# A change to a kernel

A Trainium2 kernel in raw Bass. Each change is traced through the code before it is run; then its result is given, and at the end why.

## The inputs

From the reference program:

~~~python
kernel_name = 'mk_gnn_ffn_d1_gnn_r8_ab3d14'
~~~

The reference program's inputs, by name, type and shape:

~~~text
x: float32 [12500, 256]
src: int32 [212500]
dst: int32 [212500]
L0_gnn_W: float32 [256, 256]
L0_gnn_att_src: float32 [4, 64]
L0_gnn_att_dst: float32 [4, 64]
L0_gnn_bias: float32 [256]
L0_gnn_ln_gamma: float32 [256]
L0_gnn_ln_beta: float32 [256]
L0_ffn_Wr: float32 [256, 8]
L0_ffn_br: float32 [8]
L0_ffn_W1: float32 [8, 256, 512]
L0_ffn_b1: float32 [8, 512]
L0_ffn_W2: float32 [8, 512, 256]
L0_ffn_b2: float32 [8, 256]
L0_ffn_gamma: float32 [256]
L0_ffn_beta: float32 [256]
~~~

## The kernel

This version passes the check below. Parts that the changes do not touch are left out, as marked.

~~~python
from contextlib import ExitStack
import math
import concourse.bass as bass
from concourse import mybir
F32 = mybir.dt.float32
BF16 = mybir.dt.bfloat16
I16 = mybir.dt.int16
I32 = mybir.dt.int32
U32 = mybir.dt.uint32
ALU = mybir.AluOpType
ACT = mybir.ActivationFunctionType
X = mybir.AxisListType.X
P = 128
TILES = 14
EARLY = 10
ACT_TILES = 4
CHUNK = TILES * P
GATHERS = TILES - 1
X_BATCH = 3
X_LAG = 5
X_SLOT = GATHERS // X_BATCH * X_BATCH
WALK = 5
RING = 4
ROWS_RING = 4
PAIR_RING = 4
TOP16 = (1 << 15) - 1
NEG_SLOPE, LN_EPS, DEN_EPS = 0.2, 1e-5, 1e-16
ROOT_SEED = 1597463007.0
BIG = 1e30
CAPACITY_FACTOR = 1.25
GROUP = 512
def sure_rounds(chunks):
    return ((chunks | RING - 1) - 3) // RING
def sizes(N, E):
    chunks = -(-E // CHUNK)
    sure = sure_rounds(chunks)
    steps = chunks + N // P + 1
    steps = max(0, -(-(steps - 3 - sure * RING) // (RING * WALK))) * RING * WALK + sure * RING + 3
    blocks = -(-(N + P) // (2 * P)) * 2
    groups = -(-N // GROUP)
    return chunks, steps, blocks, groups
class At:
    def __init__(self, k, mul, off):
        self.k, self.mul, self.off = k, mul, off
    def number(self, lead=0):
        return self.k * self.mul + (self.off + lead)
    def slot(self, lead=0, ring=None):
        return (self.off + lead) % (ring or self.mul)
    def landed(self, dmas, lead=0, ring=None):
        ring = ring or self.mul
        return self.k * (16 * dmas * (self.mul // ring)) + 16 * dmas * ((self.off + lead) // ring + 1)
class Ticks:
    def __init__(self, sem, names, back):
        self.sem, self.names, self.back, self.at = sem, names.split(), back, 0
        assert len(set(self.names)) == len(self.names)
    def mark(self, name, ins):
        assert self.names[self.at % len(self.names)] == name, (name, self.names[self.at % len(self.names)])
        self.at += 1
        ins.then_inc(self.sem, 1)
    def value(self, name, at, lead=0):
        n = len(self.names)
        return at.k * (n * at.mul) + ((at.off + lead + self.back) * n + self.names.index(name) + 1)
    def wait(self, eng, name, at, lead=0):
        eng.wait_ge(self.sem, self.value(name, at, lead))
    def skip(self, eng, names, at):
        i = self.names.index(names[0])
        assert self.names[i:i + len(names)] == list(names) and self.at % len(self.names) == i
        eng.wait_ge(self.sem, self.value(names[0], at) - 1)
        eng.sem_inc(self.sem, len(names))
        self.at += len(names)
    def credit(self, eng, ahead=(), rounds=0):
        full = self.back - (rounds or bool(ahead))
        self.at = self.names.index(ahead[0]) if ahead else 0
        eng.sem_inc(self.sem, len(self.names) * full + self.at)
    def rest(self, eng, ahead, then=None):
        n, a = self.names.index(then[0]) if then else len(self.names), self.at
        assert self.names[a - len(ahead):a] == list(ahead)
        if a < n:
            eng.wait_ge(self.sem, len(self.names) * (self.back - 1) + a)
            eng.sem_inc(self.sem, n - a)
        self.at = n if then else 0
def build(nc, x, src_t, dst, W, att_src, att_dst, g_bias, g_gamma, g_beta, Wr, br, W1, b1, W2, b2,
          f_gamma, f_beta, out, N, E):
    D = x.shape[1]
    H, C = att_src.shape
    NE, _, F = W1.shape
    KD, KF = D // P, F // P
    chunks, STEPS, BLOCKS, GROUPS = sizes(N, E)
    SURE = sure_rounds(chunks)
    HC1 = H * (C + 1)
    ONE, AS, AD = HC1, HC1 + 1, HC1 + 1 + H
    TW = AD + H
    R5 = 1 + H
    SR = R5 * TILES
    SHIFT, HAS = HC1, HC1 + H
    AW = HAS + 1
    SCHED = 256
    assert N + 2 * P <= TOP16
    assert STEPS + 8 <= SCHED and SR <= P and D == H * C
    QB = GROUP // P
    PAIRS = BLOCKS // 2
    PAIR = 2 * P
    LOADED = PAIRS // PAIR_RING * PAIR_RING + 3
    SCHED_AT = (3 * PAIR_RING, 9 * PAIR_RING, 11 * PAIR_RING)
    assert PAIRS >= 12 * PAIR_RING and LOADED * 2 <= BLOCKS + ROWS_RING - 1
    QL = -(-(N - (GROUPS - 1) * GROUP) // P)
    XO_ROWS = (GROUPS + 1) * GROUP
    X_ROUNDS = (3 * PAIRS // 2 - 5) // RING
    X_CHUNKS = X_ROUNDS * RING + 6
    assert 0 < X_ROUNDS < SURE and X_CHUNKS <= chunks and X_CHUNKS <= 3 * PAIRS // 2 + 2
    with ExitStack() as ctx:
        def sb(name, shape, dt=F32):
            return ctx.enter_context(nc.sbuf_tensor(name, shape, dt))
        def sem(name):
            return ctx.enter_context(nc.semaphore(name))
        bank = [ctx.enter_context(nc.psum_tensor(f"bank{i}", [P, 512], F32)) for i in range(8)]
        table = nc.dram_tensor("table", [BLOCKS * P, TW], F32, kind="Internal").ap()
        dst16 = nc.dram_tensor("dst16", [chunks * CHUNK], I16, kind="Internal").ap()
        x_src = nc.dram_tensor("x_src", [X_CHUNKS * P, D], F32, kind="Internal").ap()
        x_mid = nc.dram_tensor("x_mid", [XO_ROWS, D], F32, kind="Internal").ap()
# ... lines 121 to 183 left out
        acc = sb("acc", [P, AW])
        carry = sb("carry", [1, AW])
        r_t = sb("r_t", [1, 1])
        r_m = sb("r_m", [1, 2, H])
        r_d = sb("r_d", [1, 2 * H])
        r_f = sb("r_f", [1, 2 * H])
        r_c = sb("r_c", [1, HC1])
        zs = sb("zs", [P, H])
        ws = sb("ws", [P, H])
        selfm = sb("selfm", [P, HC1])
        mpen = sb("mpen", [P, RING])
        rden = sb("rden", [P, H])
        o = sb("o", [P, D])
        st2 = sb("st2", [P, 6])
        mv2 = sb("mv2", [P, 2])
        ln2 = sb("ln2", [P, 4])
        m_lhs = sb("m_lhs", [P, 2])
        x_o = sb("x_o", [P, 2, D + 2])
        zrow = sb("zrow", [1, D + 1])
        zcol = sb("zcol", [P, KD])
        wr_sb = sb("wr_sb", [P, KD, NE])
        rt = sb("rt", [1, 16, NE])
        top_i = sb("top_i", [1, NE], U32)
        top_ii = sb("top_ii", [1, NE], I32)
        wtop = sb("wtop", [P, 2])
        b1_sb = sb("b1_sb", [P, 2, KF])
        b2_sb = sb("b2_sb", [P, 2, D])
        b2_w = sb("b2_w", [P, D])
        fst = sb("fst", [P, QB, 6])
        fmv = sb("fmv", [P, QB, 2])
        ft = sb("ft", [P, QB])
        fv = sb("fv", [P, QB])
        fh = sb("fh", [P, QB])
        fq = sb("fq", [P, QB])
        flat_msg = msg[:, :, :, :].rearrange("p a t c -> p (a t c)")
        flat_rows = rows[:, :, :, :].rearrange("p a t c -> p (a t c)")
        flat_oh = oh[:, :, :, :].rearrange("p a t n -> p (a t n)")
        def part(flat, at, *shape):
            names = "abcd"[:len(shape)]
            assert at + math.prod(shape) <= flat.shape[1]
            return flat[:, at:at + math.prod(shape)].rearrange(
                f"p ({' '.join(names)}) -> p {' '.join(names)}", **dict(zip(names, shape)))
        n_in, n_row, n_xT = PAIR_RING * 2 * D, PAIR_RING * 2 * TW, 4 * KD * P
        x_in = part(flat_msg, 0, PAIR_RING, 2, D)
        row_out = part(flat_msg, n_in, PAIR_RING, 2, TW)
        xT = part(flat_msg, n_in + n_row, 2, 2, KD, P)
        w_att = part(flat_msg, n_in + n_row + n_xT, KD, 2, D)
        hT = part(flat_msg, 0, 2 * KF, GROUP)
        fxn = part(flat_msg, 2 * TILES * HC1 - 2 * QB * D, 2, QB, D)
        assert 2 * TILES * HC1 - 2 * QB * D >= max(TILES * HC1, 2 * KF * GROUP)
        slot_size, n_w = TILES * TW, 2 * KD * F
        EP = chunks * TILES
        wide = flat_rows[:, 0:EP].bitcast(I32)
        x_idx = flat_oh[:, 0:X_CHUNKS * TILES].bitcast(I32)
        assert 2 * EP <= GATHERS * TW
        x_parts = [slice(i, min(i + X_BATCH, X_CHUNKS)) for i in range(0, X_CHUNKS, X_BATCH)]
        x_ring = X_SLOT * (RING - 1) // X_BATCH
        narrow = flat_rows[:, EP:2 * EP].bitcast(I16)[:, 0:EP]
        fx = part(flat_rows, 0, 3, QB, D)
        w1_sb = part(flat_rows, slot_size, 2, KD, F)
        w2_sb = part(flat_rows, slot_size + n_w, 2, KF, D)
        fo = part(flat_rows, slot_size + 2 * n_w, 2, QB, D)
        fxT = part(flat_rows, 3 * slot_size, 2, KD, GROUP)
        assert 3 * QB * D <= slot_size and slot_size + 2 * n_w + 2 * QB * D <= 3 * slot_size
        s_w = sem("s_w")
        s_att = sem("s_att")
        s_aff = sem("s_aff")
        s_x = [sem(f"s_x{i}") for i in range(PAIR_RING)]
        s_tab = [sem(f"s_tab{i}") for i in range(PAIR_RING)]
        s_pad = sem("s_pad")
        s_sched = sem("s_sched")
        s_wide = sem("s_wide")
        s_narrow = sem("s_narrow")
        s_dst16 = sem("s_dst16")
        s_idx = [sem(f"s_idx{i}") for i in range(RING)]
        s_dst = [sem(f"s_dst{i}") for i in range(2)]
        s_rows = [sem(f"s_rows{i}") for i in range(RING)]
        s_win = [sem(f"s_win{i}") for i in range(RING)]
        s_xidx = sem("s_xidx")
        s_xrow = [sem(f"s_xrow{i}") for i in range(x_ring)]
        s_xsrc = [sem(f"s_xsrc{i}") for i in range(x_ring)]
        s_xdone = sem("s_xdone")
        s_xe = [sem(f"s_xe{i}") for i in range(2)]
        s_mid = sem("s_mid")
        s_fwr = sem("s_fwr")
        s_fw1 = [[sem(f"s_fw1_{i}_{half}") for half in range(2)] for i in range(2)]
        s_fb1 = sem("s_fb1")
        s_fw2 = sem("s_fw2")
        s_fx = [sem(f"s_fx{i}") for i in range(3)]
        s_stored = sem("s_stored")
        s_const = sem("s_const")
        s_pool = sem("s_pool")
        s_setup = sem("s_setup")
        s_once = sem("s_once")
        s_exp = sem("s_exp")
        s_nested = sem("s_nested")
        s_granted = sem("s_granted")
        s_dve_held = sem("s_dve_held")
        s_sp_held = sem("s_sp_held")
        s_turn = sem("s_turn")
        p1_pe = Ticks(sem("p1_pe"), "T* R0 R1", 4)
        p1_dve = Ticks(sem("p1_dve"), "xT* stats* mv*", 4)
        p1_act = Ticks(sem("p1_act"), "row0 lg0 row1 lg1 ln* rstd*", 4)
        MSGS = [f"msg{i}" for i in range((TILES - ACT_TILES) // 2)]
        dve2 = Ticks(sem("dve2"), """
            EDGE_V self_z ZE self_l LE SEL* D MASK* DMIN self_d LAST_HI* LAST_R* LAST_MID* MPEN* LAST_LO* st_m msg0 mv_m msg1 msg2 msg3 msg4
            wcur^ newseg^ node^ pen^ NODE_V* RUNMAX^ NOHAS* LASTMAX^ MTILE* r_t ohT0^ r_sc MNODE* r_mn AD* r_d1 r_d MAXSELF* ohT^ ZN*
            accshift SHIFT* mergedshift HI* REST* MID* merged0 merged1 LO* merged2 merged3 den rden
            biased0 biased1 biased2 biased3 st xstat mv gam xvar normed xmid""", 6)
        FIRST_ROW = 6
        act2 = Ticks(sem("act2"), """oh_b* we we_act msgs0 asrc^ msgs acc oh* carry rexp carried xrow xT wself selfm ln2 y2 lhs ln1 y1 xln xrstd""", 6)
        pe2 = Ticks(sem("pe2"), "nodemax* agg lT^ xrow xT lastT^ turned^ expand* half router carry", 6)
        sp2 = Ticks(sem("sp2"), "stored", 6)
        fin = At(0, 1, 0)
        fin_dve = Ticks(sem("fin_dve"), "st_m mv_m", 0)
        fin_act = Ticks(sem("fin_act"), "ln2 y2 lhs", 0)
        ROOT = "v vh seed sq0 t0 r0 sq1 t1 r1 sq2 t2 rstd".split()
        DVE3_A = ["st", "mv"] + ROOT + ["xn", "xT"]
        ROOT2 = [n + "'" for n in ROOT]
        HID = [f"h{i}" for i in range(2 * KF)]
        dve3 = Ticks(sem("dve3"), " ".join(DVE3_A) + " res b2 st2 mv2 " + " ".join(ROOT2) + " gam normed out", 2)
        act3 = Ticks(sem("act3"), " ".join(HID), 2)
        pe3 = Ticks(sem("pe3"), " ".join(HID) + " half xT out", 2)
        sp3 = Ticks(sem("sp3"), "stored", 3)
        psX = [bank[i][:, :].rearrange("p (b k n) -> p b k n", b=2, k=KD) for i in (0, 1)]
        psH = [bank[i][:, 0:D + 2 * H] for i in (2, 3, 6, 7)]
        psW = bank[4][:, 0:D + 2 * H]
        psS = bank[5]
        psT, psR, psM = bank[0][0:SR, 0:P], bank[0][:, P:P + SR], bank[0][:, P + SR:P + 4 * SR]
        psO = [bank[i][:, :].bitcast(BF16)[:, 0:TILES // 2 * P] for i in (1, 2)]
        psE = bank[3][:, 0:3 * 2 * H * TILES]
        psA = bank[4][:, 0:HC1]
        psC, psZ = bank[5][0:1, 0:AW], bank[7][0:1, 0:D + 1]
        psXT = [bank[5][:, 320:320 + P], bank[6][:, 328:328 + P]]
        psXR = bank[6][:, 64:64 + D + H]
        psV = bank[6][:, 0:TILES * H].rearrange("p (t h) -> p t h", h=H)
        psF = [bank[i][:, :] for i in (0, 1)]
        psU = [bank[i][:, :] for i in (2, 3, 4, 5)]
        psY = [bank[i][:, :].rearrange("p (q d) -> p q d", d=D) for i in (6, 7)]
        N_ATT = 3
        N_WX = N_ATT + 1
        N_LOWS = N_WX + 9
        N_DIAG = N_LOWS + 1 + 2 * 9 + 4
        N_SETUP = N_DIAG + 2
        N_MEAN = N_SETUP + 1 + 2
        N_EXP = [N_MEAN + 4, N_MEAN + 13, N_MEAN + 20]
        N_PICKED = N_EXP[2] - 1
        N_TOP = N_EXP[2] + 3
        N_EXPERT = N_TOP + 5
        WTOP = 9
        pads = [(r, min(P, XO_ROWS - r)) for r in range(N, XO_ROWS, P)]
        block = ctx.enter_context(nc.Block())
        def row(v):
            return v.rearrange("(a d) -> a d", a=1)
        def head_cols(ap):
            return ap.rearrange("p (h c) -> p h c", h=H)
        def over(ap, n):
            return ap.unsqueeze(len(ap.shape)).to_broadcast([*ap.shape, n])
        def hold(eng, counted):
            eng.sem_inc(counted, 1)
        def four(k, step, hi):
            for j in range(RING):
                step(At(k, RING, j + 1), -2, hi)
        def far_rounds(eng, total, step, long=False):
            with eng.If(total > SURE * RING + 3):
                with eng.Fori(SURE, (STEPS - 3) // RING, WALK) as far:
                    with eng.If(far * RING + 3 < total):
                        with nc.Fori(far, far + WALK, engines=[eng.engine], hint_back_edge=long) as k:
                            with eng.If(k * RING + 3 < total):
                                four(k, step, 2)
                        hold(eng, s_nested)
        def walk(eng, total, step, long=False):
            for j in range(-4, 1):
                step(At(0, RING, j), -j, 5)
            with nc.Fori(0, X_ROUNDS, engines=[eng.engine], hint_back_edge=long) as k:
                four(k, step, 5)
            hold(eng, s_nested)
            with nc.Fori(X_ROUNDS, SURE, engines=[eng.engine], hint_back_edge=long) as k:
                four(k, step, 2)
            hold(eng, s_nested)
            far_rounds(eng, total, step, long)
        def among(lo, hi):
            return [lo <= lag <= hi for lag in (-2, -1, 0, 1, 2, 3, 4, 5)]
        def behind(total):
            return [At(total // RING, RING, j) for j in (1, 2, 3)]
        def each_pair(begin, end):
            return [At(p // PAIR_RING, PAIR_RING, p % PAIR_RING) for p in range(begin, end)]
        def pair_ahead(c):
            return (c - 2) * 2 // 3
        def stage(c):
            c %= x_ring * X_BATCH
            return (c // X_SLOT + 1) * slot_size + c % X_SLOT * D
        def x_rows_out(part):
            return (x_src.rearrange("(q i) d -> q (i d)", i=X_CHUNKS)[:, part.start * D:part.stop * D],
                    flat_rows[:, bass.ds(stage(part.start), (part.stop - part.start) * D)])
        def stored_x(eng):
            eng.wait_ge(s_xdone, 1)
            hold(eng, s_nested)
        def rows_landed(at, lead, hi):
            if hi > 2:
                return at.landed(GATHERS, lead)
            return at.landed(TILES, lead) - 16 * len(range(at.slot(lead), X_ROUNDS * RING + 4, RING))
        def steps_to_run(eng):
            eng.wait_ge(s_setup, N_SETUP)
            return eng.value_load(tot_i[0:1, 0:1], min_val=SURE * RING + 3, max_val=STEPS)
        @block.sync
        def _(sp):
            sp.dma_start(wx[:, :, 0:D], W.rearrange("(k p) n -> p k n", p=P)).then_inc(s_w, 16)
            def load_pair(at, lead):
                sp.dma_start(x_in[:, at.slot(lead), :, :],
                             x[bass.ds(at.number(lead) * PAIR, PAIR), :].rearrange("(p b) d -> p b d", b=2))\
                  .then_inc(s_x[at.slot(lead)], 16)
            for b in range(3):
                load_pair(At(0, PAIR_RING, 0), b)
            sp.wait_ge(s_setup, 1)
            sp.dma_start(first[:, 0:chunks],
                         dst[0:chunks * CHUNK].rearrange("(a c e) -> a c e", a=1, e=CHUNK)[:, :, 0],
                         allow_slow_non_contiguous=True).then_inc(s_sched, 16)
            for i, v in enumerate((g_bias, g_gamma, g_beta)):
                sp.dma_start(g_aff[:, i, :], row(v).to_broadcast([P, D])).then_inc(s_aff, 16)
            sp.dma_start(wr_sb[:, :, :], Wr.rearrange("(k p) e -> p k e", p=P)).then_inc(s_fwr, 16)
            sp.dma_start(rt[:, 0, :], row(br)).then_inc(s_fwr, 16)
            for i, v in enumerate((f_gamma, f_beta)):
                sp.dma_start(f_aff[:, i, :], row(v).to_broadcast([P, D])).then_inc(s_fwr, 16)
            def store_pair(at, lead):
                p1_act.wait(sp, "lg1", at, lead)
                hold(sp, s_sp_held)
                sp.dma_start(table[bass.ds(at.number(lead) * PAIR, PAIR), :].rearrange("(p b) c -> p b c", b=2),
                             row_out[:, at.slot(lead), :, :]).then_inc(s_tab[at.slot(lead)], 16)
            def store_x(i):
                landed = sum(p.stop - p.start for p in x_parts[i % x_ring:i + 1:x_ring])
                sp.wait_ge(s_xrow[i % x_ring], 16 * landed)
                hold(sp, s_sp_held)
                sp.dma_start(*x_rows_out(x_parts[i])).then_inc(s_xsrc[i % x_ring], 16)
            def pair(at, more, stores=True):
                if more:
                    p1_pe.wait(sp, "T*", at, -2)
                    hold(sp, s_sp_held)
                    p1_dve.wait(sp, "stats*", at, -2)
                    hold(sp, s_sp_held)
                    load_pair(at, 3)
                if stores:
                    store_pair(at, -1)
                for i, p in enumerate(x_parts):
                    if pair_ahead(p.stop - 1) + X_LAG == at.number():
                        store_x(i)
            def pairs(begin, end):
                for at in each_pair(begin, end):
                    pair(at, True)
            def load_edges(at):
                slot = at.slot(1)
                c = sp.value_load(step_tab[0:1, 1, bass.ds(at.number(5), 1)], min_val=0, max_val=chunks - 1)
                sp.dma_start(idx[slot][:, :], src_t[bass.ds(c * P, P), :]).then_inc(s_idx[slot], 16)
            def load_dst(slot, c):
                sp.dma_start(dst_s[:, slot, :], dst16.rearrange("(t o e) -> t o e", o=1, e=P)
                             [bass.ds(c * TILES, TILES), :, :].to_broadcast([TILES, R5, P])).then_inc(s_dst[slot], 16)
                sp.dma_start(dst_b[:, slot, :], dst16.rearrange("(a e) -> a e", e=CHUNK)
                             [bass.ds(c, 1), :].to_broadcast([P, CHUNK])).then_inc(s_dst[slot], 16)
            def load_window(at, lead):
                slot = at.slot(lead)
                w = sp.value_load(step_tab[0:1, 0, bass.ds(at.number(lead), 1)], min_val=0, max_val=N)
                sp.dma_start(tab_w[:, slot, :], table[bass.ds(w, P), :]).then_inc(s_win[slot], 16)
                sp.dma_start(x_w[:, slot, :], x[bass.ds(w, P), :]).then_inc(s_win[slot], 16)
            def load_x(slot, c):
                sp.dma_start(xe[:, slot, :], x_src[bass.ds(c * P, P), :]).then_inc(s_xe[slot], 16)
            def step(at, lo, hi):
                before, prev, own, ahead, far, to_row, to_turn, to_load = among(lo, hi)
                if to_load:
                    dve2.wait(sp, "xstat", at, -1)
# ... lines 453 to 515 left out
            def load_group(at, lead):
                sp.dma_start(fx[:, at.slot(lead), :, :],
                             x_mid[bass.ds(at.number(lead) * GROUP, GROUP), :].rearrange("(q p) d -> p q d", p=P))\
                  .then_inc(s_fx[at.slot(lead)], 16)
# ... lines 520 to 576 left out
        def _(pool):
# ... lines 578 to 588 left out
            pool.memset(acc[:, :], 1.0).then_inc(s_pool, 1)
            pool.memset(carry[:, :], 0.0).then_inc(s_pool, 1)
            pool.memset(mask[:, :], 0.0).then_inc(s_pool, 1)
            pool.memset(x_o[:, :, :], 0.0).then_inc(s_pool, 1)
            pool.memset(turn[:, :], 0.0)
            pool.memset(rows[:, :, GATHERS, :], 1.0).then_inc(s_pool, 1)
            def gather_x(c):
                i, r = divmod(c, X_BATCH)
                if r == 0 and i >= x_ring:
                    pool.wait_ge(s_xsrc[i % x_ring], 16 * (i // x_ring))
                    hold(pool, s_granted)
                if c > 1:
                    p1_pe.wait(pool, "T*", each_pair(pair_ahead(c), PAIRS)[0])
                pool.indirect_dma_start(flat_rows[:, bass.ds(stage(c), D)], None, x,
                                        bass.IndirectOffsetOnAxis(ap=x_idx[:, c * TILES + GATHERS:(c + 1) * TILES], axis=0),
                                        bounds_check=None, oob_is_err=False).then_inc(s_xrow[i % x_ring], 16)
# ... lines 605 to 626 left out
                    hold(pool, s_granted)
                    dve2.wait(pool, MSGS[-1], at, -3)
                    hold(pool, s_granted)
                if repeated and cell == 0:
                    pool.wait_ge(s_turn, at.k * (2 * RING) + 2 * (at.off - SURE * RING))
                    hold(pool, s_granted)
                if not first_row:
                    pe2.wait(pool, "expand*", at, -3)
                if repeated:
                    pool.tensor_tensor(turn[:, cell:cell + 1], turn[:, 2:3], turn[:, 2:3], ALU.add).then_inc(s_turn, 1)
                n_tiles = GATHERS if hi > 2 else TILES
                for t in range(n_tiles):
                    if t == FIRST_ROW:
                        if not first_row:
                            pe2.wait(pool, "lT^", at, -2)
                        if repeated:
                            pool.tensor_tensor(turn[:, cell + 1:cell + 2], turn[:, 2:3], turn[:, 2:3], ALU.add).then_inc(s_turn, 1)
                    pool.indirect_dma_start(rows[:, slot, t, :], None, table,
                                            bass.IndirectOffsetOnAxis(ap=idx[slot][:, t:t + 1], axis=0),
                                            bounds_check=None, oob_is_err=False).then_inc(s_rows[slot], 16)
            for n in range(-4, SURE * RING + 1):
                first_steps = n < X_ROUNDS * RING + 3
                gather(At(0, RING, n), -n if n < 1 else -2, 5 if first_steps else 2)
            pool.sem_inc(s_turn, 2)
            far_rounds(pool, total, lambda at, lo, hi: gather(at, lo, hi, repeated=True))
            gather(behind(total)[0], -2, 1, repeated=True, cell=3)
        @block.tensor
        def _(pe):
            pe.wait_ge(s_const, 6)
            pe.wait_ge(s_w, 16)
            for k in range(KD):
                pe.matmul(psW[:, 0:D], ones[:, :], wx[:, k, 0:D], start=(k == 0), stop=(k == KD - 1))
            p1_pe.credit(pe, ahead=["T*"])
            def transpose_pair(at, lead):
                pe.wait_ge(s_x[at.slot(lead)], at.landed(1, lead))
                p1_dve.wait(pe, "xT*", at, lead - 3)
                for b in range(2):
                    for k in range(KD):
                        mm = pe.transpose(psX[(at.off + lead) % 2][:, b, k, :],
                                          x_in[:, at.slot(lead), b, k * P:(k + 1) * P], ident[:, :])
                p1_pe.mark("T*", mm)
            transpose_pair(At(0, PAIR_RING, 0), 0)
            p1_pe.rest(pe, ["T*"])
            pe.wait_ge(s_setup, N_ATT)
            for k in range(KD):
                mm = pe.matmul(psW[:, D:], ones[:, :], wx[:, k, D:], start=(k == 0), stop=(k == KD - 1))
            mm.then_inc(s_once, 1)
            pe.wait_ge(s_setup, N_WX)
            def pair(at, more):
                if more:
                    transpose_pair(at, 1)
                else:
                    p1_pe.skip(pe, ["T*"], at)
                p1_dve.wait(pe, "xT*", at, -1)
                for b in range(2):
                    p1_act.wait(pe, ("lg0", "lg1")[b], at, -2)
                    for k in range(KD):
                        mm = pe.matmul(psH[at.off % 2 * 2 + b], xT[:, at.off % 2, b, k, :], wx[:, k, :],
                                       start=(k == 0), stop=(k == KD - 1))
                    p1_pe.mark(("R0", "R1")[b], mm)
            def pairs(begin, end):
                with pe.Fori(begin // PAIR_RING, end // PAIR_RING) as k:
                    for j in range(PAIR_RING):
                        pair(At(k, PAIR_RING, j), True)
            pairs(0, SCHED_AT[0])
            pe.wait_ge(s_setup, N_LOWS)
            pe.matmul(psS[:, 0:256], ones[0:1, :], lows[0:1, 1, :], start=True, stop=True)
            pe.matmul(psS[:, 256:512], ones[0:1, :], lows[0:1, 2, :], start=True, stop=True).then_inc(s_once, 1)
            pairs(SCHED_AT[0], SCHED_AT[1])
            pe.wait_ge(s_setup, N_DIAG)
            for i in range(2):
                for half in range(2):
                    mm = pe.matmul(psS[:, i * SCHED + half * P:i * SCHED + (half + 1) * P], ones[:, :], s_diag[:, i, half, :],
                                   start=True, stop=True)
            mm.then_inc(s_once, 1)
            pairs(SCHED_AT[1], PAIRS // PAIR_RING * PAIR_RING)
            for at in each_pair(PAIRS // PAIR_RING * PAIR_RING, PAIRS):
                pair(at, at.number() < PAIRS - 1)
            p1_act.wait(pe, "lg1", each_pair(PAIRS - 1, PAIRS)[0])
            pe.matmul(bank[7][0:1, 0:D], zeros[:, 0:1], zeros[:, :], start=True, stop=False, skip_group_check=True)
            pe.matmul(bank[7][0:1, D:D + 1], zeros[:, 0:1], zeros[:, 0:1], start=False, stop=False,
                      skip_group_check=True)
            pe.matmul(psC[:, 0:D], zeros[:, 0:1], zeros[:, :], start=True, stop=True)
            pe.matmul(psC[:, D:], zeros[:, 0:1], zeros[:, 0:AW - D], start=True, stop=True)
            pe2.credit(pe, rounds=4)
            total = steps_to_run(pe)
            def step(at, lo, hi):
                s, q = at.slot(0, 2), at.slot(-1, 2)
                before, prev, own, ahead, far, to_row, to_turn, to_load = among(lo, hi)
                def sums(tiles, of, lead, name):
                    for t in tiles:
                        if t == TILES - ACT_TILES:
                            act2.wait(pe, "msgs0", at, lead)
                        elif t == TILES - ACT_TILES // 2:
                            act2.wait(pe, "msgs", at, lead)
                        elif t % 2 == 0 and t // 2 < len(MSGS):
                            dve2.wait(pe, MSGS[t // 2], at, lead)
                        mm = pe.matmul(psA, oh[:, of, t, :], msg[:, of, t, :], start=(t == 0), stop=(t == TILES - 1))
                    pe2.mark(name, mm)
                if ahead:
                    dve2.wait(pe, "LAST_LO*", at)
                    act2.wait(pe, "oh_b*", at)
                    for t in range(TILES):
                        mm = pe.matmul(psM[:, t * 3 * R5:(t + 1) * 3 * R5], oh_b[:, t, :],
                                       last_p[:, t, :, :].rearrange("p a r -> p (a r)"), start=True, stop=True)
                    pe2.mark("nodemax*", mm)
                else:
                    pe2.skip(pe, ["nodemax*"], at)
                if prev:
                    act2.wait(pe, "selfm", at, -1)
                    pe.matmul(psA, ident[:, :], selfm[:, :], start=False, stop=False)
                    sums(range(EARLY, TILES), q, -1, "agg")
                else:
                    pe2.skip(pe, ["agg"], at)
                if far:
                    act2.wait(pe, "asrc^", at)
                    pe2.mark("lT^", pe.matmul(psT, asrc[:, :], ident[:, :], start=True, stop=True))
                else:
                    pe2.skip(pe, ["lT^"], at)
                if to_row:
                    dve2.wait(pe, MSGS[-1], at)
                    act2.wait(pe, "xT", at, -1)
                    for k in range(KD):
                        mm = pe.matmul(psXR, xeT[:, k, :], wx[:, k, 0:D + H], start=(k == 0), stop=(k == KD - 1))
                    pe2.mark("xrow", mm)
                else:
                    pe2.skip(pe, ["xrow"], at)
                if to_turn:
                    pe.wait_ge(s_xe[at.slot(4, 2)], at.landed(1, 4, 2))
                    dve2.wait(pe, MSGS[-1], at)
                    act2.wait(pe, "carry", at)
                    act2.wait(pe, "xT", at, -1)
                    for k in range(KD):
                        mm = pe.transpose(psXT[k], xe[:, at.slot(4, 2), k * P:(k + 1) * P], ident[:, :])
                    pe2.mark("xT", mm)
                else:
                    pe2.skip(pe, ["xT"], at)
                if far:
                    dve2.wait(pe, "LASTMAX^", at)
                    pe2.mark("lastT^", pe.matmul(psR, lastmax[:, :], ident[0:SR, 0:SR], start=True, stop=True))
                    dve2.wait(pe, "ohT^", at)
                    act2.wait(pe, "oh*", at)
                    for t in range(TILES):
                        ps, c = psO[2 * t // TILES], t % (TILES // 2) * P
                        mm = pe.transpose(ps[:, c:c + P], ohT[:, s, t, 0:P], ident_b[:, :])
                    pe2.mark("turned^", mm)
                else:
                    pe2.skip(pe, ["lastT^", "turned^"], at)
                if ahead:
                    dve2.wait(pe, "LO*", at)
                    for t in range(TILES):
                        mm = pe.matmul(psE[:, t * 6 * H:(t + 1) * 6 * H], ohT[:, q, t, 0:P],
                                       adsh_p[:, :, :].rearrange("p a r -> p (a r)"), start=True, stop=True)
                    pe2.mark("expand*", mm)
                else:
                    pe2.skip(pe, ["expand*"], at)
                if own:
                    act2.wait(pe, "acc", at)
                    sums(range(0, EARLY), s, 0, "half")
                else:
                    pe2.skip(pe, ["half"], at)
                if prev:
                    act2.wait(pe, "lhs", at)
                    dve2.wait(pe, "mv_m", at)
                    pe2.mark("router", pe.matmul(psZ, m_lhs[:, s:s + 1], x_o[:, s, 0:D + 1], start=False, stop=False,
                                                 skip_group_check=True))
                    dve2.wait(pe, "merged3", at)
                    act2.wait(pe, "carry", at)
                    act2.wait(pe, "xT", at)
                    pe2.mark("carry", pe.matmul(psC, sel[:, at.slot(-1):at.slot(-1) + 1], acc[:, :], start=True, stop=True))
                else:
                    pe2.skip(pe, ["router", "carry"], at)
            walk(pe, total, step)
            ahead_of_last, last, over_last = behind(total)
            step(ahead_of_last, -2, 1)
            step(last, -2, 0)
            step(over_last, -2, -1)
            pe3.credit(pe, ahead=["xT"])
            def transpose_rows(at, lead):
                dve3.wait(pe, "xn", at, lead - 1)
                dve3.wait(pe, "xT", at, lead - 2)
                for k in range(KD):
                    for q in range(QB):
                        mm = pe.transpose(psF[k][:, q * P:(q + 1) * P],
                                          fxn[:, at.slot(lead), q, k * P:(k + 1) * P], ident[:, :])
                pe3.mark("xT", mm)
            def group(at):
                dve3.wait(pe, "xT", at, -1)
                for f in range(2 * KF):
                    e, fk = divmod(f, KF)
                    u = psU[f % len(psU)]
                    g = f - len(psU)
                    act3.wait(pe, HID[g], at, 0 if g >= 0 else -1)
                    if fk % (KF // 2) == 0:
                        pe.wait_ge(s_fw1[e][fk * 2 // KF], 16)
                    for k in range(KD):
                        mm = pe.matmul(u, w1_sb[:, e, k, fk * P:(fk + 1) * P], fxT[:, at.slot(), k, :],
                                       start=(k == 0), stop=(k == KD - 1))
                    pe3.mark(HID[f], mm)
                dve3.wait(pe, "res", at, -1)
                pe.wait_ge(s_setup, N_EXPERT)
                for q in range(QB):
                    if q == QB // 2:
                        pe3.mark("half", mm)
                        transpose_rows(at, 1)
                    for f in range(2 * KF):
                        e, fk = divmod(f, KF)
                        if q == 0:
                            act3.wait(pe, HID[f], at)
                        mm = pe.matmul(psY[q // 2][:, q % 2, :], hT[:, f, q * P:(q + 1) * P], w2_sb[:, e, fk, :],
                                       start=(f == 0), stop=(f == 2 * KF - 1))
                pe3.mark("out", mm)
            def last_group(at):
                n = QL * P
                dve3.wait(pe, "xT", at, -1)
                for f in range(2 * KF):
                    e, fk = divmod(f, KF)
                    g = f - len(psU)
                    act3.wait(pe, HID[g], at, 0 if g >= 0 else -1)
                    for k in range(KD):
                        mm = pe.matmul(psU[f % len(psU)][:, 0:n], w1_sb[:, e, k, fk * P:(fk + 1) * P],
                                       fxT[:, at.slot(), k, 0:n], start=(k == 0), stop=(k == KD - 1))
                    pe3.mark(HID[f], mm)
                pe3.skip(pe, ["half", "xT"], at)
                dve3.wait(pe, "res", at, -1)
                for q in range(QL):
                    for f in range(2 * KF):
                        e, fk = divmod(f, KF)
                        if q == 0:
                            act3.wait(pe, HID[f], at)
                        mm = pe.matmul(psY[q // 2][:, q % 2, :], hT[:, f, q * P:(q + 1) * P], w2_sb[:, e, fk, :],
                                       start=(f == 0), stop=(f == 2 * KF - 1))
                pe3.mark("out", mm)
            fin_act.wait(pe, "lhs", fin)
            pe.matmul(psZ, m_lhs[:, 0:1], x_o[:, 0, 0:D + 1], start=False, stop=False, skip_group_check=True)
            pe.drain().then_inc(s_once, 1)
            pe.wait_ge(s_setup, N_MEAN)
            for k in range(KD):
                mm = pe.matmul(bank[3][:, k:k + 1], zrow[0:1, k * P:(k + 1) * P], ones[0:1, 0:1], start=True, stop=True)
            mm.then_inc(s_once, 1)
            pe.wait_ge(s_setup, N_MEAN + 1)
            pe.wait_ge(s_fwr, 64)
            for k in range(KD):
                mm = pe.matmul(bank[4][0:1, 0:NE], zcol[:, k:k + 1], wr_sb[:, k, :], start=(k == 0), stop=(k == KD - 1))
            mm.then_inc(s_once, 1)
            transpose_rows(At(0, 2, 0), 0)
            pe3.rest(pe, ["xT"])
            pe.wait_ge(s_setup, N_TOP)
            pe.matmul(bank[5][:, 0:2], ones[0:1, :], rt[0:1, WTOP, 0:2], start=True, stop=True).then_inc(s_once, 1)
            pe.wait_ge(s_setup, N_TOP + 1)
            with pe.Fori(0, (GROUPS - 1) // 2) as k:
                for j in range(2):
                    group(At(k, 2, j))
            last_group(At(0, 2, GROUPS - 1))
        @block.scalar
        def _(act):
            for i, v in enumerate((att_src, att_dst)):
                act.dma_start(att[:, i, :], v.rearrange("(a h) c -> a (h c)", a=1).to_broadcast([P, D])).then_inc(s_att, 16)
            act.dma_start(x_idx, src_t[0:X_CHUNKS * P, :].rearrange("(q i) t -> q (i t)", i=X_CHUNKS)).then_inc(s_xidx, 16)
            act.preload_act_table_set("natural_log_exp_and_others")
            p1_act.credit(act, ahead=["ln*", "rstd*"])
            act.wait_ge(s_const, 6)
            for j in range(PAIR_RING):
                act.sem_inc(s_tab[j], 16)
            act.wait_ge(s_pool, 7)
            def pair_rstd(at, lead):
                s = at.slot(lead)
                p1_dve.wait(act, "mv*", at, lead - 1)
                p1_act.mark("ln*", act.activation(y1[:, s, :, 0], mv1[:, s, :, 1], ACT.Ln, bias=eps[:, 0:1]))
                p1_act.wait(act, "ln*", at, lead - 1)
                p1_act.mark("rstd*", act.activation(y1[:, s, :, 1], y1[:, s, :, 0], ACT.Exp, scale=-0.5))
            def pair(at, more):
                s = at.slot()
                p1_act.wait(act, "rstd*", at, -1)
                act.wait_ge(s_tab[s], at.k * 16 + 16)
                for b in range(2):
                    ps, y = psH[at.off % 2 * 2 + b], y1[:, s, b, 1:2]
                    p1_pe.wait(act, ("R0", "R1")[b], at)
                    p1_act.mark(("row0", "row1")[b],
                                act.activation(head_cols(row_out[:, s, b, 0:HC1])[:, :, 0:C], head_cols(ps[:, 0:D]),
                                               ACT.Copy, scale=y))
                    p1_act.mark(("lg0", "lg1")[b],
                                act.activation(row_out[:, s, b, AS:TW], ps[:, D:D + 2 * H], ACT.Copy, scale=y))
                if more:
                    pair_rstd(at, 1)
            pair_rstd(At(0, PAIR_RING, 0), 0)
            p1_act.rest(act, ["ln*", "rstd*"])
            with act.Fori(0, PAIRS // PAIR_RING) as k:
                for j in range(PAIR_RING):
                    pair(At(k, PAIR_RING, j), True)
            for at in each_pair(PAIRS // PAIR_RING * PAIR_RING, PAIRS):
                pair(at, at.number() < PAIRS - 1)
            for r, n in pads:
                act.dma_start(x_mid[r:r + n, :], zeros[0:n, :]).then_inc(s_pad, 16)
            act2.credit(act, rounds=4)
            stored_x(act)
            total = steps_to_run(act)
            def step(at, lo, hi):
                s, q = at.slot(0, 2), at.slot(-1, 2)
                before, prev, own, ahead, far, to_row, to_turn, to_load = among(lo, hi)
                def copy_one_hots(to):
                    half = TILES // 2
                    for i in range(2):
                        ins = act.activation(to[:, i * half:(i + 1) * half, :],
                                             psO[i].rearrange("p (t n) -> p t n", n=P), ACT.Copy)
                    return ins
                def messages(tiles, name):
                    for t in tiles:
                        for h in range(H):
                            ins = act.activation(head_cols(msg[:, s, t, :])[:, h, :],
                                                 head_cols(rows[:, at.slot(), t, 0:HC1])[:, h, :], ACT.Copy,
                                                 scale=we[:, t, h:h + 1])
                    act2.mark(name, ins)
# ... lines 940 to 969 left out
                if prev:
                    pe2.wait(act, "agg", at)
                    dve2.wait(act, "biased3", at, -1)
                    pe2.wait(act, "carry", at, -1)
                    act2.mark("acc", act.activation(acc[:, 0:HC1], psA, ACT.Copy))
                else:
# ... lines 976 to 981 left out
                if before:
                    pe2.wait(act, "carry", at, -1)
                    act2.mark("carry", act.activation(carry[:, :], psC, ACT.Copy))
                else:
                    act2.skip(act, ["carry"], at)
                if prev:
                    dve2.wait(act, "r_d", at)
                    act2.mark("rexp", act.activation(r_f[:, :], r_d[:, :], ACT.Exp))
                    act2.wait(act, "rexp", at)
                    act2.wait(act, "carry", at)
                    for h in range(H):
                        ins = act.activation(head_cols(r_c[:, :])[:, h, :], head_cols(carry[:, 0:HC1])[:, h, :],
                                             ACT.Copy, scale=r_f[:, h:h + 1])
                    act2.mark("carried", ins)
# ... lines 996 to 1004 left out
                else:
                    act2.skip(act, ["xrow"], at)
                if to_turn:
                    pe2.wait(act, "xT", at)
                    for k in range(KD):
                        ins = act.activation(xeT[:, k, :], psXT[k], ACT.Copy)
                    act2.mark("xT", ins)
                else:
# ... lines 1013 to 1037 left out
                else:
                    act2.skip(act, ["ln2", "y2", "lhs", "ln1", "y1"], at)
                if to_turn:
                    dve2.wait(act, "xvar", at)
                    act2.mark("xln", act.activation(xln[:, 0:1], xmv[:, 1:2], ACT.Ln, bias=eps[:, 0:1]))
# ... lines 1043 to 1062 left out
            def group(at, n):
                for f in range(2 * KF):
                    e, fk = divmod(f, KF)
                    pe3.wait(act, HID[f], at)
                    if f == 0:
                        pe3.wait(act, "out", at, -1)
                    act3.mark(HID[f], act.activation(hT[:, f, 0:n], psU[f % len(psU)][:, 0:n], ACT.Gelu,
                                                     bias=b1_sb[:, e, fk:fk + 1]))
# ... lines 1071 to 1076 left out
        def _(dve):
            done = [0]
            def link(ins):
                done[0] += 1
                ins.then_inc(s_setup, 1)
                dve.wait_ge(s_setup, done[0])
# ... lines 1083 to 1097 left out
            def prepare_next(p):
                prepare(At(p // PAIR_RING, PAIR_RING, p % PAIR_RING), 1)
# ... lines 1100 to 1183 left out
            def step(at, lo, hi, beside=None):
                s, q = at.slot(0, 2), at.slot(-1, 2)
                s4, q4, n4 = at.slot(), at.slot(-1), at.slot(1)
                before, prev, own, ahead, far, to_row, to_turn, to_load = among(lo, hi)
                left_out = []
                def settle():
                    if left_out:
                        dve2.skip(dve, left_out, at)
                        left_out.clear()
                def done(name):
                    if name not in left_out:
                        dve2.wait(dve, name, at)
                def mark(on, name, make):
                    if on:
                        settle()
                        dve2.mark(name, make())
                    else:
                        left_out.append(name)
                def head(ap, h):
                    return head_cols(ap)[:, h, :]
                def one_hots(half):
                    t = slice(half * TILES // 2, (half + 1) * TILES // 2)
                    return dve.tensor_scalar(ohT[:, s, t, 0:P], dst_b[:, s, :].rearrange("p (t n) -> p t n", n=P)[:, t, :],
                                             node[:, s:s + 1], None, ALU.is_equal)
                def message(name):
                    t = 2 * MSGS.index(name)
                    mark(own, name, lambda: dve.tensor_tensor(
                        msg[:, s, t:t + 2, :].rearrange("p t (h c) -> p t h c", h=H),
                        rows[:, s4, t:t + 2, 0:HC1].rearrange("p t (h c) -> p t h c", h=H),
                        over(psV[:, t:t + 2, :], C + 1), ALU.mult))
                def row_stats():
                    if to_turn:
                        dve.wait_ge(s_xe[at.slot(4, 2)], at.landed(1, 4, 2))
                    mark(to_turn, "xstat", lambda: dve.bn_stats(xst[:, :], xe[:, at.slot(4, 2), :]))
                def row_variance():
                    done("xstat")
                    hold(dve, s_dve_held)
                    act2.wait(dve, "xln", at, -1)
                    hold(dve, s_dve_held)
                    mark(to_turn, "xvar", lambda: dve.bn_aggr(xmv[:, :], xst[:, :]))
                if lo > 2:
                    i, j = dve2.names.index("xstat"), dve2.names.index("xvar")
# ... lines 1226 to 1245 left out
                mark(own, "LE", lambda: dve.scalar_tensor_tensor(
                    out=ze[:, :, :], in0=ze[:, :, :], scalar=NEG_SLOPE, in1=ze[:, :, :], op0=ALU.mult, op1=ALU.max))
                pe2.wait(dve, "carry", at, -2)
                mark(ahead, "SEL*", lambda: dve.tensor_tensor(
                    sel[:, n4:n4 + 1], node[:, q:q + 1], wcur[:, q, 1:2], ALU.is_equal))
# ... lines 1251 to 1307 left out
                if prev:
                    act2.wait(dve, "carry", at)
                mark(prev, "r_t", lambda: dve.tensor_scalar(r_t[:, :], carry[:, HAS:HAS + 1], BIG, -BIG, ALU.mult, ALU.add))
                if far:
                    pe2.wait(dve, "expand*", at, -1)
# ... lines 1313 to 1315 left out
                done("r_t")
                mark(prev, "r_sc", lambda: dve.tensor_scalar(r_sc, carry[:, SHIFT:HAS], r_t[:, 0:1], None, ALU.add))
                done("MTILE*")
                mark(ahead, "MNODE*", lambda: dve.tensor_reduce(
# ... lines 1320 to 1346 left out
                def merged(h):
                    first_row = head(acc[0:1, 0:HC1], h)
                    mark(prev, f"merged{h}", lambda: dve.scalar_tensor_tensor(
                        out=first_row, in0=first_row, scalar=r_f[:, H + h:H + h + 1], in1=head(r_c[:, :], h),
                        op0=ALU.mult, op1=ALU.add))
# ... lines 1352 to 1364 left out
                def biased(h):
                    c = slice(h * C, (h + 1) * C)
                    mark(prev, f"biased{h}", lambda: dve.scalar_tensor_tensor(
                        out=o[:, c], in0=head(acc[:, 0:HC1], h)[:, 0:C], scalar=rden[:, h:h + 1], in1=g_aff[:, 0, c],
                        op0=ALU.mult, op1=ALU.add))
# ... lines 1370 to 1396 left out
            def normalise_row(at, at3, lead, q):
                return dve.tensor_scalar(fxn[:, at.slot(lead), q, :], fx[:, at3.slot(lead), q, :], fmv[:, q, 0:1],
                                         ft[:, q:q + 1], ALU.subtract, ALU.mult)
            def normalise(at, at3, lead):
                stats_of(at, at3, lead)
                root_of(at, lead - 1, DVE3_A[2:])
                for q in range(QB):
                    ins = normalise_row(at, at3, lead, q)
                dve3.mark("xn", ins)
            def move_transposed(at, lead):
                s = at.slot(lead)
                pe3.wait(dve, "xT", at, lead - 1)
                for k in range(KD):
                    ins = dve.tensor_copy(fxT[:, s, k, :], psF[k])
                dve3.mark("xT", ins)
            def moments_of(at, lead, names, rows_of, n_q):
                for q in range(n_q):
                    ins = dve.bn_stats(fst[:, q, :], rows_of(q))
                dve3.mark(names[0], ins)
                dve3.wait(dve, names[0], at, lead)
                hold(dve, s_dve_held)
                for q in range(n_q):
                    ins = dve.bn_aggr(fmv[:, q, :], fst[:, q, :])
                dve3.mark(names[1], ins)
                dve3.wait(dve, names[1], at, lead)
            def stats_of(at, at3, lead):
                dve.wait_ge(s_fx[at3.slot(lead)], at3.landed(1, lead))
                moments_of(at, lead - 1, DVE3_A[0:2], lambda q: fx[:, at3.slot(lead), q, :], QB)
            def root_of(at, lead, names):
                def own(name):
                    dve3.wait(dve, name, at, lead)
# ... lines 1428 to 1444 left out
                def own(name):
                    dve3.wait(dve, name, at)
# ... lines 1447 to 1490 left out
            dve.wait_ge(s_once, 5)
            link(dve.tensor_copy(zcol[:, :], bank[3][:, 0:KD]))
            dve3.mark("xn", normalise_row(ahead2, ahead3, 0, 3))
            dve.wait_ge(s_once, 6)
            link(dve.tensor_tensor(rt[:, 1, :], bank[4][0:1, 0:NE], rt[:, 0, :], ALU.add))
            exps = [0]
            def softmax(src, to):
                link(dve.tensor_reduce(rt[:, 15, 0:1], rt[:, src, :], X, ALU.max))
                link(dve.tensor_scalar(rt[:, 14, :], rt[:, src, :], rt[:, 15, 0:1], None, ALU.subtract))
                assert done[0] == N_EXP[exps[0]]
                exps[0] += 1
                dve.wait_ge(s_exp, exps[0])
                link(dve.tensor_reduce(rt[:, 15, 1:2], rt[:, 13, :], X, ALU.add))
                link(dve.reciprocal(rt[:, 15, 2:3], rt[:, 15, 1:2]))
                link(dve.tensor_scalar(rt[:, to, :], rt[:, 13, :], rt[:, 15, 2:3], None, ALU.mult))
# ... lines 1506 to 1523 left out
            dve.wait_ge(s_once, 7)
            link(dve.tensor_copy(wtop[:, :], bank[5][:, 0:2]))
            move_transposed(ahead2, 0)
            dve3.rest(dve, DVE3_A)
# ... lines 1528 to 1539 left out
def kernel(**inputs):
# ... lines 1541 to 1543 left out
    N, E = inputs["x"].shape[0], inputs["src"].shape[0]
# ... lines 1545 to 1553 left out
    def tiles(a):
        return _np.ascontiguousarray(a.reshape(chunks, TILES, P).transpose(0, 2, 1)).reshape(chunks * P, TILES)
    arrays = {"x_rows": rows, "src_tiles": tiles(src), "dst": dst}
    arrays.update((k, host[k]) for k in _WEIGHTS)
    nc = _bacc.Bacc("TRN2", target_bir_lowering=False, num_devices=1)
    args = [nc.dram_tensor(f"in_{k}", a.shape, mybir.dt.from_np(a.dtype), kind="ExternalInput").ap()
            for k, a in arrays.items()]
    args.append(nc.dram_tensor("out_0", (N, rows.shape[1]), F32, kind="ExternalOutput").ap())
# ... lines 1562 to 1564 left out
PAD_NODE = 1 << 20
_WEIGHTS = ["L0_gnn_W", "L0_gnn_att_src", "L0_gnn_att_dst", "L0_gnn_bias", "L0_gnn_ln_gamma", "L0_gnn_ln_beta",
# ... lines 1567 to 1569 left out
~~~

## The check

Each version is built for the chip and then run in the instruction-level simulator with its race detector on. The run must end, and the outputs must be finite and agree with the reference within bounds. A version can fail by a data race, a semaphore race, a deadlock, NaN or inf, wrong values, a read of memory that it has not written, or a refusal by the build. The simulator fills memory that was never written with NaN and refuses most reads of bytes that still belong to an earlier tile.

## Change 1, to the kernel above

~~~diff
--- before.py
+++ after.py
@@ -754,7 +754,6 @@
                 if to_turn:
                     pe.wait_ge(s_xe[at.slot(4, 2)], at.landed(1, 4, 2))
                     dve2.wait(pe, MSGS[-1], at)
-                    act2.wait(pe, "carry", at)
                     act2.wait(pe, "xT", at, -1)
                     for k in range(KD):
                         mm = pe.transpose(psXT[k], xe[:, at.slot(4, 2), k * P:(k + 1) * P], ident[:, :])
~~~

### Trace

1. The diff has one hunk. In the TensorE `step`, under `if to_turn:`, the line `act2.wait(pe, "carry", at)` goes. It touches the semaphore of `act2` (tick `carry`), the PE transposes into `psXT[0] = bank[5][:, 320:448]` and `psXT[1] = bank[6][:, 328:456]`, and through the tick the ScalarE read of `psC = bank[5][0:1, 0:AW]`. No shape, slot, index or increment changes.

2. What the removed wait covered. The tick is marked by `act2.mark("carry", act.activation(carry[:, :], psC, ACT.Copy))`, which reads partition 0 of bank 5 from column 0. The transposes with k=0 write bank 5, columns 320 to 447, all 128 partitions. The byte ranges are disjoint, since `psC` spans `AW = H*(C+1)+H+1` columns; with H=4 and C=64 that is 265. The bank and the quadrant of partitions 0-31 are the same. The Trainium skill's PSUM page says that a TensorE write and a ScalarE read in one bank and quadrant at the same time collide, even at disjoint columns.

3. When both run. `among(lo, hi)` gives `before` at lag -2 and `to_turn` at lag 4. In the prologue j=-4..0, lo is 4,3,2,1,0, so `before` is false and only `to_turn` runs; no psC read by ACT there. In the first loop `four(k, step, 5)` calls with lo=-2, hi=5, so from at=1 (k=0, j=0) both are true. The assertion `0 < X_ROUNDS` makes at least four such steps. In a middle trip the same holds. The last trip of that loop is at=X_ROUNDS*4; afterwards hi=2 turns `to_turn` off, and PE skips `xT`.

4. Question: does another wait order ACT's `carry` of step n before PE's `xT` of step n? The remaining waits are `s_xe`, `dve2.wait(pe, MSGS[-1], at)` and `act2.wait(pe, "xT", at, -1)`. The last is a tick of step n-1, before ACT's `carry` of n. The `s_xe` load is a DMA issued earlier for a row four steps ahead; its printed wait is on `xstat` of at -1.

5. Does `msg4` of step n follow ACT's `carry` of n? The tick order in `dve2` puts `msg4` before `wcur^` and `r_t`. The printed `if prev: act2.wait(dve, "carry", at)` stands just ahead of `r_t`, so DVE takes that tick after `msg4`. The lines 1251 to 1307 with the messages are left out; the printed placement gives no sign of an earlier wait.

6. Earlier PE waits on `act2` in the same step: `oh_b*` and `asrc^` of n, `msgs0`, `msgs`, `selfm` and `xT` of n-1. In the `act2` order `oh_b* we we_act msgs0 asrc^ msgs acc oh* carry`, the latest is `asrc^`, position 5; `carry` is position 9. PE's wait on `oh*` of n comes in the `far` branch after `xT`, and it too is before `carry`. None covers it.

7. The reverse direction: could ACT's `carry` of n wait for PE's `xT` of n? It waits `pe2.wait(act, "carry", at, -1)`, and the `acc` before it waits `agg` of n. In `pe2`, `agg` precedes `xT`. So after `agg` ACT may read psC while PE passes `lT^` and `xrow` and starts the transposes. Neither order holds.

8. Bank 6 side: `psXT[1]` shares the bank with `psV` and `psXR`. The wait on `MSGS[-1]` remains for DVE's reads of `psV`, and the ACT `xrow` read comes after `carry` on ACT; its wait lies in lines left out. The hunk does not bear on it directly.

9. Values and counts. PE's later matmul into psC still waits `act2.wait(pe, "carry", at)` and `act2.wait(pe, "xT", at)`, so the carry bytes cannot be overwritten before they are read. Its companion wait on `xT` also keeps bank 5 apart in the other direction. No tick count changes, so `Ticks.value` stays right and no wait can hang. The increments of `act2` and of `pe2` remain each with a single engine.

10. Weighing: from at=1 on, ACT's read of psC and PE's transpose into `psXT[0]` stand in one bank and quadrant with no path either way. The bytes are disjoint, so values alone would not expose it in a byte model, and nothing blocks. The expected first failure is a PSUM bank conflict on bank 5, reported as a data race.

Verdict before the run: it fails with a data race (chance of passing: 7 in 100).

### Result

The version failed with a data race.

~~~text
PsumBankConflict: PSUM bank conflict (core 0): Activation READ(bank5) and the earlier PE WRITE(bank5) both use PSUM bank 5, partitions 0-31, and nothing orders them: the earlier instruction is PE instruction #569 and engine Activation is only synchronized with PE instructions through #565.
Prior Instruction I-9967 :  PE Matmult wait:S[act2]>=R[PE_tmp_9955] out=[dt.float32@bank5_set+320:[[512, 128], [1, 128]]] in=[dt.float32@ident_set:[[128, 128], [1, 128]], dt.float32@xe_set+256:[[512, 128], [1, 128]]] start_tensor_calc=True stop_tensor_calc=True is_transpose=True tile_size=(128, 128) tile_position=(0, 0) 
Current Instruction I-12553 : ACT Activation wait:S[pe2]>=R[Activation_tmp_12545] out=[dt.float32@carry_set:[[265, 1], [1, 265]]] in=[dt.float32@bank5_set:[[512, 1], [1, 265]], 0, 1, 0] func=ActivationFunctionType.Copy  update:S[act2]++1
~~~

## Why change 1 failed

Another version passed the same check. Against the failing version:

~~~diff
--- before.py
+++ after.py
@@ -314,7 +314,7 @@
         psE = bank[3][:, 0:3 * 2 * H * TILES]
         psA = bank[4][:, 0:HC1]
         psC, psZ = bank[5][0:1, 0:AW], bank[7][0:1, 0:D + 1]
-        psXT = [bank[5][:, 320:320 + P], bank[6][:, 328:328 + P]]
+        psXT = [bank[3][:, 352:352 + P], bank[6][:, 328:328 + P]]
         psXR = bank[6][:, 64:64 + D + H]
         psV = bank[6][:, 0:TILES * H].rearrange("p (t h) -> p t h", h=H)
         psF = [bank[i][:, :] for i in (0, 1)]
@@ -772,6 +772,8 @@
                 else:
                     pe2.skip(pe, ["lastT^", "turned^"], at)
                 if ahead:
+                    if to_turn:
+                        act2.wait(pe, "xT", at)
                     dve2.wait(pe, "LO*", at)
                     for t in range(TILES):
                         mm = pe.matmul(psE[:, t * 6 * H:(t + 1) * 6 * H], ohT[:, q, t, 0:P],
@@ -791,7 +793,6 @@
                                                  skip_group_check=True))
                     dve2.wait(pe, "merged3", at)
                     act2.wait(pe, "carry", at)
-                    act2.wait(pe, "xT", at)
                     pe2.mark("carry", pe.matmul(psC, sel[:, at.slot(-1):at.slot(-1) + 1], acc[:, :], start=True, stop=True))
                 else:
                     pe2.skip(pe, ["router", "carry"], at)
~~~

The removed `act2.wait(pe, "carry", at)` was what kept PE's transpose into `psXT[0] = bank[5][:, 320:320 + P]` behind ScalarE's read of `psC = bank[5][0:1, 0:AW]` in the same step. Columns 0-264 and 320-447 are disjoint, but both accesses use bank 5, partitions 0-31.

PE's remaining waits there are `s_xe`, `MSGS[-1]` and `xT` of the step before; none follows `carry` of this step. ScalarE had waited for `agg` of this step. After it PE issues `lT^` (one matmul), `xrow` (two) and then the first transpose, so #565 to #569 likely runs from `agg` to that transpose. In the passing kernel the removed line stood before it.

Hunk 1 cures it by moving `psXT[0]` to bank 3, columns 352-479, beyond `psE`'s 3\*2\*4\*14 = 336. Hunk 2 makes the `psE` matmuls wait for ScalarE's `xT` read in the bank now shared. Hunk 3 drops the same wait before the `psC` matmul, which no longer shares a bank with `psXT`.

The rule is the message's bank-and-quadrant check, and the Trainium skill's PSUM page agrees: a TensorE write and a ScalarE read overlapping there collide even at disjoint columns, raising status 1004, with wrong reads possible. A chip would be harmed whenever they overlap; not run.

The trace in hindsight. Steps 2, 6 and 7 decided it: same bank and quadrant at disjoint columns, the latest covering tick `asrc^` at position 5 against `carry` at 9, and `agg` before `xT` in the `pe2` order. The 265 columns in step 2 match the message's `[1, 265]`, and `bank5_set+320` matches the transpose.

Steps 4, 5 and 8 rested partly on left-out lines: whether the `s_xe` load or an unseen DVE wait before `msg4` follows `carry`, and where the wait for the ScalarE `xrow` read sits. The message settles the first two: nothing ordered this pair. The bank 6 point in step 8 is not settled by it. The trace named no second fault.

To carry over. When a cross-engine wait before a TensorE write is removed, list every ScalarE or VectorE access to the same PSUM bank and 32-partition quadrant, disjoint columns included, and check that some remaining wait orders each one before the write, or the write before it.
